# A change to a kernel

A Trainium2 kernel in raw Bass. Each change is traced through the code before it is run; then its result is given, and at the end why.

## The inputs

From the reference program:

~~~python
kernel_name = 'mk_perceiver_d1_seqx_r2_47e76e'
~~~

The reference program's inputs, by name, type and shape:

~~~text
x: float32 [8, 64, 512]
ctx_1024: float32 [8, 1601, 512]
L0_xattn_W_Q: float32 [512, 512]
L0_xattn_b_Q: float32 [512]
L0_xattn_W_K: float32 [512, 512]
L0_xattn_b_K: float32 [512]
L0_xattn_W_V: float32 [512, 512]
L0_xattn_b_V: float32 [512]
L0_xattn_W_O: float32 [512, 512]
L0_xattn_b_O: float32 [512]
L0_attn_Wq: float32 [512, 512]
L0_attn_Wk: float32 [512, 512]
L0_attn_Wv: float32 [512, 512]
L0_attn_lq1: float32 [16]
L0_attn_lq2: float32 [16]
L0_attn_lk1: float32 [16]
L0_attn_lk2: float32 [16]
L0_attn_Wo: float32 [512, 512]
L0_attn_bo: float32 [512]
L0_attn_ln1_g: float32 [512]
L0_attn_ln1_b: float32 [512]
L0_attn_ln2_g: float32 [512]
L0_attn_ln2_b: float32 [512]
L0_attn_W1: float32 [2048, 512]
L0_attn_b1: float32 [2048]
L0_attn_W2: float32 [512, 2048]
L0_attn_b2: float32 [512]
L0_ffn_gate_weight: float32 [32, 512]
L0_ffn_e_score_correction_bias: float32 [32]
L0_ffn_experts_gate_up: float32 [32, 512, 512]
L0_ffn_experts_down: float32 [32, 512, 256]
L0_ffn_shared_gate_w: float32 [512, 512]
L0_ffn_shared_up_w: float32 [512, 512]
L0_ffn_shared_down_w: float32 [512, 512]
~~~

## The kernel

This version passes the check below. Parts that the changes do not touch are left out, as marked.

~~~python
from contextlib import ExitStack
import numpy as np
import concourse.bass as bass
from concourse import mybir
F32 = mybir.dt.float32
F32R = mybir.dt.float32r
BF16 = mybir.dt.bfloat16
ALU = mybir.AluOpType
ACT = mybir.ActivationFunctionType
AX = mybir.AxisListType
P = 128
B, L, D = 8, 64, 512
S = 1601
T = B * L
# ... lines 15 to 21 left out
ST = -(-S // P)
LAST = S - (ST - 1) * P
NV = -(-ST // 2)
V_BANK = [6, 7, 6, 7, 6, 4, 5]
# ... lines 26 to 30 left out
E, I = 32, 256
# ... lines 32 to 40 left out
def mm3(nc, out, a_hi, a_lo, b_hi, b_lo, start, stop):
    nc.tensor.matmul(out, a_hi, b_hi, start=start, stop=False)
    nc.tensor.matmul(out, a_hi, b_lo, start=False, stop=False)
    return nc.tensor.matmul(out, a_lo, b_hi, start=False, stop=stop)
def queries_and_cross_attention(nc, a, keep):
    ident, ones, wkv_hi, wkv_lo, bk, bv, oT = (keep[n] for n in ("ident", "ones", "wkv_hi", "wkv_lo", "bk", "bv", "oT"))
    wkv_raw, c_hi, c_lo, c_raw, slab, x1, q, k, v, att, att2, small = (
        keep[n] for n in ("wkv_raw", "c_hi", "c_lo", "c_raw", "slab", "x1", "q", "k", "v", "att", "att2", "small"))
    signals = []
    with ExitStack() as ctx:
# ... lines 51 to 81 left out
        ps = ctx.enter_context(nc.psum_tensor("ps_x", [P, 8, 512], F32))
# ... lines 83 to 87 left out
        v_full, v_hi_done, v_lo_done = sem("x_v_full"), sem("x_v_hi_done"), sem("x_v_lo_done")
        sc_full, sc_kept = sem("x_sc_full"), sem("x_sc_kept")
# ... lines 90 to 92 left out
        pv_full, rsb_done, o_done = sem("x_pv_full"), sem("x_rsb_done"), sem("x_o_done")
# ... lines 94 to 113 left out
            return b // 2 - 1 if b >= 2 and b % 2 == 1 else None
        def ring(t):
            return slice(P * (t % 2), P * (t % 2) + P)
        qx_loaded, qw_loaded, ident_loaded, bq_loaded, bk_loaded, bv_loaded = (
            sem(f"q_{n}_loaded") for n in ("x", "w", "ident", "bq", "bk", "bv"))
        wkv_loaded = [sem(f"q_wkv_loaded{i}") for i in range(2)]
        ones_done, zeros_done, bqs_done = sem("q_ones_done"), sem("q_zeros_done"), sem("q_bqs_done")
        q_step, q_std_done, xn_done, tr_full = sem("q_step"), sem("q_std_done"), sem("q_xn_done"), sem("q_tr_full")
        xT_hi_done, xT_lo_done = sem("q_xT_hi_done"), sem("q_xT_lo_done")
        wq_hi_done, wq_lo_done, wkv_hi_done, wkv_lo_done = sem("q_wq_hi_done"), sem("q_wq_lo_done"), sem("q_wkv_hi_done"), sem("q_wkv_lo_done")
        q_full, q_hi_done, q_lo_done, q_stored = sem("q_full"), sem("q_hi_done"), sem("q_lo_done"), [sem(f"q_stored{i}") for i in range(2)]
        block = ctx.enter_context(nc.Block())
        scale = float(DK) ** -0.5
        def rows(st):
            return P if st < ST - 1 else LAST
        def tiles(t):
            return [st for st in (2 * t, 2 * t + 1) if st < ST]
        def chunk(n):
            return slice(CW * n, CW * n + CW)
        HALVES_AT = [(0, 1), (2, 3)] + [(i,) for i in range(4, 16)]
        KEY_BANKS = 3
# ... lines 135 to 140 stand in the diff
                sp.dma_start(c_raw[:, :, chunk(c)], a["ctxT"][NCH * b + c]).then_inc(c_loaded[c], 16)
            def load_queries(u, h):
                sp.wait_ge(q_stored[h], 32)
                for i in range(4):
                    r = slice(32 * i, 32 * i + 32)
                    sp.dma_start(f32(qbd[r, h].rearrange("p x g n -> p (x g) n")[:, :, 64 * (i % 2):64 * (i % 2) + 64]),
                                 a["q_dram"][h, r, :, L * (u // 2):L * (u // 2) + L]).then_inc(qbd_loaded[h], 16)
            def load_slab(t, w):
                if w == 0:
                    if t:
                        sp.wait_ge(red_done, 24 * t)
                elif w == 1:
                    sp.wait_ge(x1_full, t + 1)
                else:
                    sp.wait_ge(qkv_full, 3 * t + w - 1)
                sp.dma_start(slab[:], a["slabs"][w].rearrange("p k n -> p (k n)")).then_inc(slab_loaded, 16)
            def load_x(t):
                if t:
                    sp.wait_ge(x1_stored, 16 * t)
                    sp.wait_ge(w01_done, 2 * t)
                sp.dma_start(x1[:], a["x"][P * t:P * t + P]).then_inc(xt_loaded, 16)
# ... lines 162 to 168 left out
            def unit(b, h):
# ... lines 170 to 175 left out
                if h == 1 and b < B - 1:
# ... lines 177 to 179 left out
                if b < B - 1:
# ... lines 181 to 198 left out
            load_chunk(0, 3)
            sp.dma_start(wkv_raw[:, :, D:], a["w_qkv"][2]).then_inc(wkv_loaded[1], 16)
            sp.dma_start(bv[:], a["b_V"]).then_inc(bv_loaded, 16)
            sp.wait_ge(zeros_done, 1)
            for h in range(2):
                sp.wait_ge(q_lo_done, 2 * h + 2)
                for x, part in enumerate((q_hi, q_lo)):
                    sp.dma_start(a["q_dram"][h, :, 2 * x:2 * x + 2], f32(part[:, 2 * h:2 * h + 2])).then_inc(q_stored[h], 16)
            sp.wait_ge(q_stored[1], 32)
            for h in range(2):
                load_queries(h, h)
            sp.dma_start(small["lam4"][:], a["lambdas"].partition_broadcast(P)).then_inc(small_loaded, 16)
            sp.dma_start(small["cols1"][:], a["ln1"]).then_inc(small_loaded, 16)
            for b in range(B):
                unit(b, 0)
                unit(b, 1)
            sp.wait_ge(v_full, B * 14)
            for r, line in enumerate(keep["rows"]):
                sp.dma_start(line, a["rows"][r].partition_broadcast(P)).then_inc(keep["row_loaded"], 16)
            sp.wait_ge(x1_stored, 16 * (TT - 1))
            sp.dma_start(x1[:], a["x"][P * (TT - 1):]).then_inc(keep["x_loaded"], 16)
# ... lines 220 to 229 stand in the diff
        def _(pool):
            def split(b, c):
                pool.wait_ge(c_loaded[c], b * 16 + 16)
                if (b, c) != (0, 1):
                    nc.gpsimd.tensor_tensor(c_hi[:, :, chunk(c)], c_raw[:, :, chunk(c)],
                                            ones[:, 0:1].unsqueeze(2).to_broadcast([P, KD, CW]), ALU.mult).then_inc(split_hi, 1)
                pool.wait_ge(split_hi, b * 4 + (c + 1))
                nc.gpsimd.tensor_tensor(c_lo[:, :, chunk(c)], c_raw[:, :, chunk(c)], f32(c_hi[:, :, chunk(c)]),
                                        ALU.subtract).then_inc(split_done, 1)
            def add_bias(t):
                pool.wait_ge(o_done, 2 + 4 * (2 * t + 2))
                nc.gpsimd.tensor_tensor(oT[:, :, ring(t)], oT[:, :, ring(t)], bv[:].unsqueeze(2).to_broadcast([P, KD, P]),
                                        ALU.add).then_inc(o_biased, 1)
            def query_key(t, i):
                if i >= 2:
                    pool.wait_ge(red_done, 24 * t + i - 1)
                else:
                    pool.wait_ge(qkv_full, 3 * t + 3)
                    pool.wait_ge(qkv_done, 3 * t + 2)
                shape = [P, 2, 2 * H2, D2]
# ... lines 250 to 260 left out
            def attended(t, i):
# ... lines 262 to 264 left out
                elif i >= 2:
# ... lines 266 to 283 left out
            for b in range(B):
                t = tile_in(b)
                if t is not None:
# ... lines 287 to 292 left out
                    continue
# ... lines 294 to 297 left out
                if b < B - 1:
# ... lines 299 to 301 left out
                if b < B - 1:
# ... lines 303 to 310 left out
        def _(pe):
            def keys(b, h, n, half, unit_before=None):
                c, m = n // 2, n % 2
                if half == 0:
                    if b == 0 and h == 0 and n == 0:
                        pe.wait_ge(wkv_lo_done, 1)
                    if h == 0 and m == 0:
                        pe.wait_ge(split_done, b * 4 + (c + 1))
                    if n >= KEY_BANKS:
                        pe.wait_ge(k_lo_done, b * 16 + (8 * h + n - KEY_BANKS + 1))
                    elif unit_before is not None:
                        ub, uh = unit_before
                        pe.wait_ge(sc_kept, ub * 16 + (8 * uh + (8 if n == 2 else 7)))
                f = slice(P * (2 * h + m), P * (2 * h + m) + P)
                for k in (2 * half, 2 * half + 1):
                    ins = mm3(nc, ps[:, n % KEY_BANKS, 0:CW], wkv_hi[:, k, f], wkv_lo[:, k, f], c_hi[:, k, chunk(c)], c_lo[:, k, chunk(c)],
                              k == 0, k == KD - 1)
                if half == 1:
                    ins.then_inc(k_full, 1)
            def values(b, h, v):
                if (b, h, v) == (0, 0, 0):
                    pe.wait_ge(wkv_lo_done, 2)
# ... lines 333 to 338 stand in the diff
                    pe.wait_ge(o_done, b * 4 + (2 * h + v - 4))
                f = slice(D + 256 * h, D + 256 * h + 256)
                for st in tiles(v):
# ... lines 342 to 348 stand in the diff
                g, n = STEPS[i]
                if i == 0:
                    pe.wait_ge(k_lo_done, b * 16 + (8 * h + 8))
                    pe.wait_ge(qbd_loaded[h], b * 64 + 64)
                elif i == 1:
                    if b or h:
                        pe.wait_ge(rsb_done, b * 4 + 2 * h)
                    if h == 1 and tile_in(b) is not None:
                        pe.wait_ge(qkv_done, 3 * tile_in(b) + 1)
                    if h == 0 and tile_at(b) is not None:
                        pe.wait_ge(qkv_done, 3 * tile_at(b) + 3)
                else:
                    pe.wait_ge(sc_kept, b * 16 + (8 * h + i - 1))
                low = (slice(0, 64), slice(64, 128))
                out = [ps[:, 2 * (i % 2) + j, 0:CW] for j in range(2)]
                for j, r in enumerate(low):
                    mm3(nc, out[j], qbd[r, h, 0, g], qbd[r, h, 1, g], kT_hi[r, g, chunk(n)], kT_lo[r, g, chunk(n)],
                        True, True).then_inc(sc_full, 1)
            def sums(b, h, g):
                if g == 0:
                    pe.wait_ge(sc_kept, b * 16 + (8 * h + 8))
                else:
                    pe.wait_ge(rsb_done, b * 4 + (2 * h + 1))
                    if tile_in(b) is not None and h == 0:
                        pe.wait_ge(x1_done, tile_in(b) + 1)
                    if tile_in(b) is not None and h == 1:
                        pe.wait_ge(qkv_done, 3 * tile_in(b) + 2)
                pe.wait_ge(diag_done, b * 8 + (4 * h + 2 * g + 2))
                for j in range(2):
                    ins = nc.tensor.matmul(ps[:, 3, 256 * g + P * j:256 * g + P * j + P], ones[:], diag[:, g, j], start=True, stop=True)
                ins.then_inc(sums_full, 1)
# ... lines 380 to 386 stand in the diff
                    pe.wait_ge(exp_done, b * 8 + (4 * h + 2 * g + 2))
                for st in tiles(t):
                    r = rows(st)
                    for j in range(2):
                        c = 256 * (st % 2) + P * j
                        ins = nc.tensor.transpose(ps[0:r, 6 + n % 2, c:c + P], prob[:, 2 * g + j, P * st:P * st + r], ident[:])
                ins.then_inc(pT_full, 1)
# ... lines 394 to 400 stand in the diff
                for st in tiles(t):
                    r = rows(st)
                    for j in range(2):
                        ins = nc.tensor.matmul(ps[:, 4 + g, 256 * j:256 * j + 256], vv[0:r, st, 2 * g + j].rearrange("p l c -> p (l c)"),
                                               pT[0:r, n % 2, st % 2, j].rearrange("p l c -> p (l c)"),
                                               start=(st == 0 and j == 0), stop=(st == ST - 1 and j == 1))
                if t == NV - 1:
                    ins.then_inc(pv_full, 1)
            def select(b, h, g):
                pe.wait_ge(both_done, b * 4 + (2 * h + g + 1))
                for j in range(2):
                    ins = nc.tensor.matmul(ps[:, 4 + g, 0:P], sel[:, j], both[:, g, j], start=(j == 0), stop=(j == 1))
                ins.then_inc(o_full, 1)
            def attend(t):
                pe.wait_ge(slab_loaded, 64 * t + 16)
                pe.wait_ge(o_biased, t + 1)
                pe.wait_ge(row_loaded, 16 * t + 16)
                pe.wait_ge(rsb_done, 4 * (2 * t + 2) + 1)
                nc.tensor.matmul(ps[:, AUX], ones[0:1, :], row, start=True, stop=False)
                for g in range(KD):
                    ins = nc.tensor.matmul(ps[:, AUX], oT[:, g, ring(t)], slab[:, D * g:D * g + D], start=False, stop=(g == KD - 1))
                ins.then_inc(x1_full, 1)
            def turn_h(t):
                pe.wait_ge(h_done, t + 1)
                pe.wait_ge(rsb_done, 4 * (2 * t + 2) + 2)
                for g in range(KD):
                    ins = nc.tensor.transpose(ps[:, AUX, P * g:P * g + P], h_in[:, P * g:P * g + P], ident[:])
                ins.then_inc(hT_full, 1)
            def project(t, w):
                pe.wait_ge(hT_done, t + 1)
                pe.wait_ge(slab_loaded, 64 * t + 16 * (w + 2))
                if w:
                    pe.wait_ge(rsb_done, 4 * (2 * t + 2) + 2 + w)
                for g in range(KD):
                    ins = nc.tensor.matmul(ps[:, AUX], hT[:, g], slab[:, D * g:D * g + D], start=(g == 0), stop=(g == KD - 1))
                ins.then_inc(qkv_full, 1)
# ... lines 437 to 443 stand in the diff
                    if v == 1 and (b or h):
                        select(*((b, 0) if h else (b - 1, 1)), 1)
# ... lines 446 to 451 stand in the diff
                            keys(nb, nh, half // 2, half % 2, (b, h))
                        if (g, t) == (1, 3):
                            select(b, h, 0)
                        if t:
                            weigh(b, h, g, t - 1)
                        elif g:
                            weigh(b, h, 0, NV - 1)
                        if new is not None and (g, t) == (0, 4):
                            if h == 0:
                                attend(new)
                            else:
                                project(new, 1)
                        if new is not None and (g, t) == (1, 4):
                            if h == 0:
                                turn_h(new)
                            else:
                                project(new, 2)
                        if new is not None and (g, t) == (1, 6) and h == 0:
                            project(new, 0)
                weigh(b, h, 1, NV - 1)
            for n in range(8):
# ... lines 473 to 482 left out
                if n == 3:
                    pe.wait_ge(wq_lo_done, 1)
                    pe.wait_ge(xT_lo_done, KD)
                    for G in range(KD):
                        for k in range(KD):
                            ins = mm3(nc, ps[:, 4 + G], wq_hi[:, k, P * G:P * G + P], wq_lo[:, k, P * G:P * G + P],
                                      xnT_hi[:, k], xnT_lo[:, k], k == 0, k == KD - 1)
                        ins.then_inc(q_full, 1)
            for b in range(B):
                unit(b, 0, False)
                unit(b, 1, b == B - 1)
            select(B - 1, 1, 1)
        @block.scalar
        def _(act):
            def keys(b, h, n):
                c, m = n // 2, n % 2
                act.wait_ge(k_full, b * 16 + (8 * h + n + 1))
                nc.scalar.activation(kT_hi[:, m, chunk(c)], ps[:, n % KEY_BANKS, 0:CW], ACT.Identity,
                                     bias=bk[:, 2 * h + m:2 * h + m + 1]).then_inc(k_hi_done, 1)
            def values(b, h, v):
# ... lines 503 to 509 stand in the diff
                nc.scalar.activation(prob[:, p, 0:S], prob[:, p, 0:S], ACT.Exp, bias=nmax[:, p:p + 1],
                                     accum_out=psums[:, p:p + 1]).then_inc(exp_done, 1)
            def inverses(b, h, g):
                act.wait_ge(inv_done, b * 4 + (2 * h + g + 1))
                for j in range(2):
                    nc.scalar.activation(diag[:, g, j], ident[:], ACT.Copy, scale=rinv[:, 2 * g + j:2 * g + j + 1]
                                         ).then_inc(diag_done, 1)
            def turned(b, h, g, t):
                n = 7 * g + t
                act.wait_ge(pT_full, b * 28 + (14 * h + n + 1))
                w, r = len(tiles(t)), rows(2 * t)
                nc.scalar.copy(pT[0:r, n % 2, 0:w, :, 0].rearrange("p a j c -> p (a j) c"),
                               ps[0:r, 6 + n % 2, 0:256 * w].rearrange("p (a c) -> p a c", c=P)).then_inc(pT_hi_done, 1)
            def sums(b, h, g):
                act.wait_ge(sums_full, b * 4 + (2 * h + g + 1))
                act.wait_ge(o_done, b * 4 + (2 * h + g + 1))
                nc.scalar.copy(rsb[:, g], ps[:, 3, 256 * g:256 * g + 256]).then_inc(rsb_done, 1)
            def std_first(t):
                act.wait_ge(n_step, 5 * t + 5)
                nc.scalar.activation(small["std2"][:, :, t:t + 1], small["var2"][:, :, t:t + 1], ACT.Sqrt).then_inc(n_std_done, 1)
# ... lines 530 to 536 left out
                    ins = nc.scalar.activation(hT[:, g], ps[:, AUX, P * g:P * g + P], ACT.Identity, bias=small["cols1"][:, 1, g:g + 1],
                                               scale=small["cols1"][:, 0, g:g + 1])
                ins.then_inc(hT_done, 1)
            def query_key(t, w):
                act.wait_ge(qkv_full, 3 * t + w + 1)
                if t:
                    act.wait_ge(on_stored, 16 * t)
                nc.scalar.mul((q, k)[w].rearrange("p (c h) d -> p h d c", c=2), ps[:, AUX].rearrange("p (h d c) -> p h d c", h=H2, c=2),
                              (float(D2) ** -0.5, 1.0)[w]).then_inc(qkv_done, 1)
            def value(t):
                act.wait_ge(qkv_full, 3 * t + 3)
                if t:
                    act.wait_ge(ms_step, 3 * t)
                nc.scalar.copy(v.rearrange("p d h -> p h d"), ps[:, AUX].rearrange("p (h d) -> p h d", h=H2)).then_inc(qkv_done, 1)
            def head_exponentials(t):
                act.wait_ge(soft_step, 5 * t + 5)
                nc.scalar.activation(att[:], att[:], ACT.Exp).then_inc(exp_done2, 1)
            def unit(b, h, last):
                nb, nh = (b, 1) if h == 0 else (b + 1, 0)
                new, old = tile_in(b), tile_at(b)
                if h == 0 and old is not None:
# ... lines 558 to 564 stand in the diff
                    if (b, h, v) == (2, 0, 1):
                        act.wait_ge(lam_step, 2)
                        nc.scalar.activation(small["lexp"][:], small["lsum"][:], ACT.Exp).then_inc(lexp_done, 1)
                    if v in (3, 4):
                        exponentials(b, h, v - 3)
# ... lines 570 to 575 stand in the diff
                            inverses(b, h, t // 6)
                        for half in () if last else HALVES_AT[7 * g + t]:
                            if half % 2:
                                keys(nb, nh, half // 2)
                        if t == 3:
                            sums(b, h, g)
                        if new is not None and h == 0 and (g, t) == (1, 0):
                            std_first(new)
                            if new:
                                root(new - 1)
                        if new is not None and h == 0 and (g, t) == (1, 5):
                            turned_h(new)
                        if new is not None and h == 1 and (g, t) == (0, 5):
                            query_key(new, 1)
                        if last and (g, t) == (1, 5):
                            root(TT - 2)
            act.wait_ge(ones_done, 1)
            nc.scalar.activation(q_std[:], ones[:, 0:TT], ACT.Sqrt)
            act.wait_ge(wkv_loaded[0], 16)
            nc.scalar.copy(wkv_hi[:, :, 0:D], wkv_raw[:, :, 0:D]).then_inc(wkv_hi_done, 1)
            act.wait_ge(c_loaded[0], 16)
            nc.scalar.copy(c_hi[:, :, chunk(0)], c_raw[:, :, chunk(0)]).then_inc(split_hi, 1)
# ... lines 598 to 602 left out
            nc.scalar.copy(c_hi[:, :, chunk(1)], c_raw[:, :, chunk(1)]).then_inc(split_hi, 1)
# ... lines 604 to 609 left out
            for n in range(2, 4):
                keys(0, 0, n)
            act.wait_ge(bqs_done, 1)
            for G in range(KD):
                act.wait_ge(q_full, G + 1)
                nc.scalar.activation(q_hi[:, G], ps[:, 4 + G], ACT.Identity, bias=bqs[:, G:G + 1]).then_inc(q_hi_done, 1)
            act.wait_ge(wkv_loaded[1], 16)
            nc.scalar.copy(wkv_hi[:, :, D:], wkv_raw[:, :, D:]).then_inc(wkv_hi_done, 1)
            for n in range(4, 8):
                keys(0, 0, n)
            for b in range(B):
                unit(b, 0, False)
                unit(b, 1, b == B - 1)
        @block.vector
        def _(dve):
            def keys(b, h, n):
                c, m = n // 2, n % 2
                dve.wait_ge(k_hi_done, b * 16 + (8 * h + n + 1))
                nc.vector.scalar_tensor_tensor(kT_lo[:, m, chunk(c)], ps[:, n % KEY_BANKS, 0:CW], bk[:, 2 * h + m:2 * h + m + 1],
                                               f32(kT_hi[:, m, chunk(c)]), ALU.add, ALU.subtract).then_inc(k_lo_done, 1)
            def values(b, h, v):
# ... lines 631 to 637 stand in the diff
                g, n = STEPS[i]
                w = min(CW, S - CW * n)
                for j in range(2):
                    p = 2 * g + j
                    dve.wait_ge(sc_full, b * 32 + (16 * h + 2 * i + j + 1))
                    ins = nc.vector.tensor_scalar(prob[:, p, CW * n:CW * n + w], ps[:, 2 * (i % 2) + j, 0:w], 0.0, None, ALU.add, ALU.max,
                                                  accum_out=pmax[:, p, n:n + 1])
                ins.then_inc(sc_kept, 1)
                if n == NCH - 1:
                    dve.wait_ge(sc_kept, b * 16 + (8 * h + i + 1))
                    nc.vector.tensor_reduce(nmax[:, 2 * g:2 * g + 2], pmax[:, 2 * g:2 * g + 2], AX.X, ALU.max, negate=True
                                            ).then_inc(max_done, 1)
            def sums(b, h, g):
                dve.wait_ge(exp_done, b * 8 + (4 * h + 2 * g + 2))
                nc.vector.reciprocal(rinv[:, 2 * g:2 * g + 2], psums[:, 2 * g:2 * g + 2]).then_inc(inv_done, 1)
            def turned(b, h, g, t):
                n = 7 * g + t
                w, r = len(tiles(t)), rows(2 * t)
                dve.wait_ge(pT_hi_done, b * 28 + (14 * h + n + 1))
                nc.vector.tensor_tensor(pT[0:r, n % 2, 0:w, :, 1].rearrange("p a j c -> p (a j) c"),
                                        ps[0:r, 6 + n % 2, 0:256 * w].rearrange("p (a c) -> p a c", c=P),
# ... lines 659 to 664 left out
            def output(b, h, g):
                dve.wait_ge(rsb_done, b * 4 + (2 * h + g + 1))
                dve.wait_ge(o_full, b * 4 + (2 * h + g + 1))
                if b >= 4 and b % 2 == 0 and h == 0 and g == 0:
                    dve.wait_ge(x1_full, b // 2 - 1)
                for i in range(4):
                    rows_ = slice(32 * i, 32 * i + 32)
                    c = slice(64 * i, 64 * i + 64)
                    own = slice(64 * (i % 2), 64 * (i % 2) + 64)
                    ins = nc.vector.tensor_tensor(oT[rows_, 2 * h + g, L * (b % 4):L * (b % 4) + L], ps[rows_, 4 + g, own], rsb[rows_, g, c], ALU.mult)
                ins.then_inc(o_done, 1)
# ... lines 676 to 701 left out
            def reduce(t, n):
                i, out = (n, att) if n < 16 else (n - 16, o)
                width = 4 * H2 if n < 16 else 4 * D2
                dve.wait_ge(prod_done, 24 * t + n + 1)
                nc.vector.tensor_reduce(out[:, width * i:width * i + width],
                                        slab[:, 2 * D * (i % 2):2 * D * (i % 2) + 2 * D].rearrange("p (a d) -> p a d", d=D2), AX.X,
                                        ALU.add).then_inc(red_done, 1)
# ... lines 709 to 735 left out
                c = (1.0 - LAMBDA_INIT) ** -2
                nc.vector.tensor_scalar(small["mse"][:], small["ms"][:], c / (2 * D2), c * EPS, ALU.mult, ALU.add).then_inc(ms_step, 1)
            def root(t):
                dve.wait_ge(rms_done, t + 1)
                nc.vector.reciprocal(small["rrms"][:], small["rms"][:]).then_inc(ms_step, 1)
            def behind_values(b, h, v):
                t = tile_in(b)
                if t and h == 0 and v < 4:
                    reduce(t - 1, 20 + v)
                if t and h == 0 and v == 5:
                    mean_square(t - 1)
                t = tile_at(b)
                if t is None:
                    return
                if h == 0:
                    reduce(t, v)
                    return
                if v == 0:
                    row_max(t)
                if v == 1:
                    less_max(t)
                if v == 3:
                    row_sum(t)
                if b == B - 1 and v > 4:
                    reduce(t, 11 + v)
            def behind_turn(b, h, g, s):
                t = tile_in(b)
                if t is not None and h == 0:
                    if (g, s) == (0, 5):
                        tile_sum(t)
                    if (g, s) == (0, 6):
                        tile_variance(t)
                    if (g, s) == (1, 1):
                        if t:
                            root(t - 1)
                        tile_normed(t)
                t = tile_at(b)
                if t is None:
                    return
                n = 7 * g + s
                if h == 0:
                    if n < 9:
                        reduce(t, 7 + n)
                    if n == 9:
                        clean_low(t)
                    if n == 10:
                        clean_high(t)
                elif b < B - 1:
                    if n in (8, 9, 10, 12):
                        reduce(t, 16 + (0, 1, 2, None, 3)[n - 8])
                else:
                    if n in (1, 2, 4, 6, 8, 9):
                        reduce(t, 18 + (1, 2, 4, 6, 8, 9).index(n))
                    if n == 11:
                        mean_square(t)
                    if n == 13:
                        root(t)
            def lam_sums():
                dve.wait_ge(small_loaded, 32)
                nc.vector.tensor_tensor(small["lprod"][:], small["lam4"][:, 0:2], small["lam4"][:, 2:4], ALU.mult).then_inc(lam_step, 1)
                dve.wait_ge(lam_step, 1)
                nc.vector.tensor_reduce(small["lsum"][:], small["lprod"][:], AX.X, ALU.add).then_inc(lam_step, 1)
            def lam_value():
                dve.wait_ge(lexp_done, 1)
                nc.vector.tensor_tensor(small["ldif"][:], small["lexp"][:, 0:1], small["lexp"][:, 1:2], ALU.subtract).then_inc(lam_step, 1)
                dve.wait_ge(lam_step, 3)
                nc.vector.tensor_scalar(small["lam"][:], small["ldif"][:], LAMBDA_INIT, None, ALU.add).then_inc(lam_step, 1)
            def unit(b, h, last):
                nb, nh = (b, 1) if h == 0 else (b + 1, 0)
# ... lines 805 to 811 stand in the diff
                    behind_values(b, h, v)
                    for i in STEPS_BEHIND[v]:
                        scores(b, h, i)
                    if (b, h, v) == (1, 0, 1):
                        lam_sums()
                    if (b, h, v) == (2, 0, 6):
                        lam_value()
                sums(b, h, 0)
# ... lines 820 to 825 stand in the diff
                        if (g, t) == (0, 5):
                            sums(b, h, 1)
                        if (g, t) == (1, 1):
                            add_halves(b, h, 0)
                        if (g, t) == (1, 4):
                            output(b, h, 0)
                        behind_turn(b, h, g, t)
            nc.vector.memset(ones[:], 1.0).then_inc(ones_done, 1)
            dve.wait_ge(wkv_hi_done, 1)
            nc.vector.tensor_tensor(wkv_lo[:, :, 0:D], wkv_raw[:, :, 0:D], f32(wkv_hi[:, :, 0:D]), ALU.subtract).then_inc(wkv_lo_done, 1)
            dve.wait_ge(split_hi, 1)
            nc.vector.tensor_tensor(c_lo[:, :, chunk(0)], c_raw[:, :, chunk(0)], f32(c_hi[:, :, chunk(0)]), ALU.subtract).then_inc(split_done, 1)
            dve.wait_ge(qx_loaded, 16)
            for t in range(TT):
                ins = nc.vector.bn_stats(q_stats[:, t], xn[:, t])
            ins.then_inc(q_step, 1)
            dve.wait_ge(q_step, 1)
            for t in range(TT):
                ins = nc.vector.bn_aggr(q_mv[:, t], q_stats[:, t])
            ins.then_inc(q_step, 1)
            dve.wait_ge(q_step, 2)
# ... lines 847 to 853 left out
            dve.sem_inc(o_done, 2)
# ... lines 855 to 880 left out
            for b in range(B):
                unit(b, 0, False)
                unit(b, 1, b == B - 1)
            add_halves(B - 1, 1, 1)
            output(B - 1, 1, 1)
    nc.clear_and_free_semaphores(signals)
    nc.all_engine_barrier()
def last_head_and_feed_forward(nc, a, keep):
# ... lines 889 to 898 left out
    with ExitStack() as ctx:
# ... lines 900 to 916 left out
        ps = ctx.enter_context(nc.psum_tensor("ps_h", [P, 8, 512], F32))
# ... lines 918 to 948 left out
        def kind(n):
# ... lines 950 to 952 left out
        def multiply(eng, n, buffer):
            what, i = kind(n)
# ... lines 955 to 976 left out
        def _(pool):
            def product(n):
                if n not in by_pool:
                    return
                m = by_pool.index(n)
# ... lines 982 to 1025 left out
        def _(act):
# ... lines 1027 to 1073 left out
            for n in range(4 * FT):
                if n in (48, 52, 60):
                    std_third((48, 52, 60).index(n))
# ... lines 1077 to 1096 left out
        def _(dve):
            def reduce(n):
                what, i = kind(n)
                out, width = (att, 4 * H2) if what == "qk" else (o, 4 * D2)
                if n in by_pool:
                    m = by_pool.index(n)
                    summed = prod[:, m % NP]
                    dve.wait_ge(prod_done, m + 1)
                else:
                    m = by_vector.index(n)
                    summed = vprod[:, m % NPV]
                    if m >= NPV:
                        dve.wait_ge(red_done, by_vector[m - NPV] + 1)
                    operands_ready(dve, n)
                    multiply(nc.vector, n, summed).then_inc(vprod_done, 1)
                    dve.wait_ge(vprod_done, m + 1)
                nc.vector.tensor_reduce(out[:, width * i:width * i + width], summed.rearrange("p (a d) -> p a d", d=D2), AX.X,
                                        ALU.add).then_inc(red_done, 1)
# ... lines 1115 to 1175 left out
            for n in range(NQ):
                reduce(n)
# ... lines 1178 to 1204 left out
            for n in range(NQ, NQ + NA):
                reduce(n)
# ... lines 1207 to 1328 left out
def route_and_experts(nc, a, keep):
# ... lines 1330 to 1333 left out
    with ExitStack() as ctx:
# ... lines 1335 to 1373 left out
        gate, bias, before = sb("r_gate", [P, KD, E]), sb("r_bias", [P, E]), sb("r_before", [P, P])
# ... lines 1375 to 1390 left out
        ps = ctx.enter_context(nc.psum_tensor("ps_e", [P, 8, 512], F32))
# ... lines 1392 to 1442 left out
        def _(sp):
# ... lines 1444 to 1456 left out
            sp.dma_start(before[:], a["before"]).then_inc(b_loaded, 16)
# ... lines 1458 to 1522 left out
        def _(dve):
# ... lines 1524 to 1593 left out
            def first(n, values, top, gt, eq, cum, left, sel, width):
                for t in range(TT):
                    ins = nc.vector.max(top[:, t], values[:, t])
                link(ins)
                level = top[:, :, n - 1:n].to_broadcast([P, TT, width])
                nc.vector.tensor_tensor(gt[:], values[:], level, ALU.is_gt)
                link(nc.vector.tensor_tensor(eq[:], values[:], level, ALU.is_equal))
# ... lines 1601 to 1759 left out
        def _(pe):
# ... lines 1761 to 1776 left out
            def gate_up(i, r):
# ... lines 1778 to 1780 left out
                for g in range(KD):
                    c = slice(P * g, P * g + P)
                    ins = mm3(nc, ps[:, GU], xT_hi[:, r % 2, c], xT_lo[:, r % 2, c], gu_hi[:, r % 3, g], gu_lo[:, b, g],
# ... lines 1784 to 1835 left out
            for t in range(TT):
# ... lines 1837 to 1839 left out
                ins = nc.tensor.matmul(ps[:, 1, c], before[:], esel[:, t], start=(t == 0), stop=True)
# ... lines 1841 to 1892 left out
INPUTS = ("x", "identity", "b_Q", "b_K", "b_V", "w_qkv", "ctxT", "slabs", "rows", "ln1", "ln2", "b1", "lambdas",
          "gateT", "e_bias", "before", "slot", "token", "shared", "w_gu", "w_dn")
def build(nc, a):
    a["q_dram"] = nc.dram_tensor("q_dram", (2, P, 4, T), F32, kind="Internal").ap()
    a["xm_dram"] = nc.dram_tensor("xm_dram", (P + T, D), F32, kind="Internal").ap()
    for n, tiles in (("x1", TT - 1), ("on", TT - 2)):
        a[n + "_dram"] = nc.dram_tensor(n + "_dram", (P * tiles, D), F32, kind="Internal").ap()
    for i in range(2):
        a[f"acc{i}"] = nc.dram_tensor(f"acc{i}", (T + P, D), F32, kind="Internal").ap()
    with ExitStack() as ctx:
# ... lines 1903 to 1906 left out
        with ExitStack() as own:
# ... lines 1908 to 1911 left out
            keep["c_hi"] = sb(own, "c_hi", [P, KD, SP_], F32R)
# ... lines 1913 to 1944 left out
def _layout(i):
    x, h, f = (lambda n: i["L0_xattn_" + n]), (lambda n: i["L0_attn_" + n]), (lambda n: i["L0_ffn_" + n])
    ctx = np.zeros((B, SP_, D), np.float32)
# ... lines 1948 to 1959 left out
    return {
# ... lines 1961 to 1964 left out
        "ctxT": np.ascontiguousarray(ctx.reshape(B, NCH, CW, KD, P).transpose(0, 1, 4, 3, 2)).reshape(B * NCH, P, KD, CW),
# ... lines 1966 to 1973 left out
        "before": np.triu(np.ones((P, P), np.float32), 1),
# ... lines 1975 to 1980 left out
def kernel(**inputs):
# ... lines 1982 to 1985 left out
    args = {n: nc.dram_tensor(n, arrays[n].shape, F32, kind="ExternalInput").ap() for n in INPUTS}
    args["out"] = nc.dram_tensor("out", (T, D), F32, kind="ExternalOutput").ap()
    build(nc, args)
    result = run_bass_kernel_spmd(nc, [{n: np.ascontiguousarray(v) for n, v in arrays.items()}], core_ids=[0])
    return result.results[0]["out"].reshape(B, L, D)
~~~

## The check

Each version is built for the chip and then run in the instruction-level simulator with its race detector on. The run must end, and the outputs must be finite and agree with the reference within bounds. A version can fail by a data race, a semaphore race, a deadlock, NaN or inf, wrong values, a read of memory that it has not written, or a refusal by the build. The simulator fills memory that was never written with NaN and refuses most reads of bytes that still belong to an earlier tile.

## Change 1, to the kernel above

~~~diff
--- before.py
+++ after.py
@@ -135,6 +135,12 @@
         STEPS = [(g, n) for g in range(2) for n in range(NCH)]
         STEPS_BEHIND = [(0, 1), (), (2, 3), (), (4, 5), (6, 7), ()]
         freed_by = (2, 4, 5, NV)
+        END = (B - 1, 1)
+        END_ORDER = [("v", 0), ("s", 0), ("s", 1), ("s", 2), ("s", 3), ("v", 1), ("s", 4), ("s", 5), ("v", 2), ("s", 6), ("s", 7)]
+        END_VALUE = {0: 3, 1: 4, 2: 5, 3: 6}
+        END_BANK = [6, 7, 6, 0, 1, 2, 0]
+        def value_bank(b, h, v):
+            return END_BANK[v] if (b, h) == END else V_BANK[v]
         @block.sync
         def _(sp):
             def load_chunk(b, c):
@@ -220,10 +226,10 @@
             sp.dma_start(keep["x1_in"], a["x1_dram"].rearrange("(t p) d -> p t d", p=P)).then_inc(keep["tiles_loaded"], 16)
             sp.wait_ge(on_stored, 16 * (TT - 2))
             sp.dma_start(keep["on_in"], a["on_dram"].rearrange("(t p) d -> p t d", p=P)).then_inc(keep["tiles_loaded"], 16)
-            for s in (1, 2):
+            for s in (4, 1, 2):
                 sp.dma_start(keep["slabs"][s], a["slabs"][s]).then_inc(keep["w_loaded"][s], 16)
             sp.wait_ge(red_done, 24 * (TT - 1))
-            for s in (0, 4, 3, 5, 6, 7, 8):
+            for s in (0, 3, 5, 6, 7, 8):
                 place = slab[:].rearrange("p (k n) -> p k n", k=KD) if s == 0 else keep["slabs"][s]
                 sp.dma_start(place, a["slabs"][s]).then_inc(keep["w_loaded"][s], 16)
         @block.gpsimd
@@ -333,6 +339,10 @@
                     pe.wait_ge(q_lo_done, KD)
                 if v < 2:
                     pe.wait_ge(pT_lo_done, b * 28 + (14 * h + 13 + v))
+                elif (b, h) == END and v > 2:
+                    pe.wait_ge(sc_kept, b * 16 + (8 * h + (7 if v < 5 else 8)))
+                    if v == 6:
+                        pe.wait_ge(v_lo_done, b * 14 + (7 * h + 4))
                 elif v < 5:
                     pe.wait_ge(v_lo_done, b * 14 + (7 * h + v - 1))
                 else:
@@ -342,7 +352,7 @@
                     r = rows(st)
                     for k in range(KD):
                         s = slice(P * st, P * st + r)
-                        ins = mm3(nc, ps[0:r, V_BANK[v], 256 * (st % 2):256 * (st % 2) + 256], c_hi[:, k, s],
+                        ins = mm3(nc, ps[0:r, value_bank(b, h, v), 256 * (st % 2):256 * (st % 2) + 256], c_hi[:, k, s],
                                   c_lo[:, k, s], wkv_hi[:, k, f], wkv_lo[:, k, f], k == 0, k == KD - 1)
                 ins.then_inc(v_full, 1)
             def scores(b, h, i):
@@ -380,7 +390,7 @@
             def turn(b, h, g, t):
                 n = 7 * g + t
                 if n < 2:
-                    pe.wait_ge(v_lo_done, b * 14 + (7 * h + 5 - n))
+                    pe.wait_ge(v_lo_done, b * 14 + (7 * h + (5 if (b, h) != END else 3) - n))
                 else:
                     pe.wait_ge(pT_lo_done, b * 28 + (14 * h + 14 + n - 1))
                 if t == 0:
@@ -394,7 +404,11 @@
             def weigh(b, h, g, t):
                 n = 7 * g + t
                 pe.wait_ge(pT_lo_done, b * 28 + (14 * h + 14 + n + 1))
-                if t == 0:
+                if (b, h) == END and g == 0:
+                    pe.wait_ge(v_lo_done, b * 14 + (7 * h + t + 1))
+                if (b, h) == END and t == 0:
+                    pe.wait_ge(o_done, b * 4 + (2 * h + 1 + g))
+                elif t == 0:
                     pe.wait_ge(v_lo_done, b * 14 + (7 * h + 6 + g))
                 if g == 0 and t == NV - 1:
                     pe.wait_ge(v_lo_done, b * 14 + (7 * h + 7))
@@ -437,7 +451,14 @@
             def unit(b, h, last):
                 nb, nh = (b, 1) if h == 0 else (b + 1, 0)
                 new = tile_in(b)
-                for v in range(NV):
+                for kind, n in END_ORDER if last else ():
+                    if kind == "v":
+                        values(b, h, n)
+                    else:
+                        scores(b, h, n)
+                    if (kind, n) == ("v", 1):
+                        select(b, 0, 1)
+                for v in () if last else range(NV):
                     values(b, h, v)
                     for i in STEPS_BEHIND[v]:
                         scores(b, h, i)
@@ -446,6 +467,8 @@
                 for g in range(2):
                     for t in range(NV):
                         turn(b, h, g, t)
+                        if last and g == 0 and t in END_VALUE:
+                            values(b, h, END_VALUE[t])
                         if t == 2:
                             sums(b, h, g)
                         for half in () if last else HALVES_AT[7 * g + t]:
@@ -503,7 +526,7 @@
                 act.wait_ge(v_full, b * 14 + (7 * h + v + 1))
                 w, r = len(tiles(v)), rows(2 * v)
                 nc.scalar.copy(vv[0:r, 2 * v:2 * v + w, :, 0].rearrange("p a j c -> p (a j) c"),
-                               ps[0:r, V_BANK[v], 0:256 * w].rearrange("p (a c) -> p a c", c=64)).then_inc(v_hi_done, 1)
+                               ps[0:r, value_bank(b, h, v), 0:256 * w].rearrange("p (a c) -> p a c", c=64)).then_inc(v_hi_done, 1)
             def exponentials(b, h, p):
                 if p % 2 == 0:
                     act.wait_ge(max_done, b * 4 + (2 * h + p // 2 + 1))
@@ -558,7 +581,14 @@
                     value(old)
                 if h == 1 and new is not None:
                     query_key(new, 0)
-                for v in range(NV):
+                if last:
+                    values(b, h, 0)
+                    values(b, h, 1)
+                    exponentials(b, h, 0)
+                    values(b, h, 2)
+                    exponentials(b, h, 1)
+                    head_exponentials(old)
+                for v in () if last else range(NV):
                     values(b, h, v)
                     if v == 2 and h == 1 and old is not None:
                         head_exponentials(old)
@@ -570,6 +600,8 @@
                 for g in range(2):
                     for t in range(NV):
                         turned(b, h, g, t)
+                        if last and g == 0 and t in END_VALUE:
+                            values(b, h, END_VALUE[t])
                         if (g, t) in ((0, 1), (0, 3)):
                             exponentials(b, h, 2 + t // 2)
                         if (g, t) in ((0, 0), (0, 6)):
@@ -631,7 +663,7 @@
                 w, r = len(tiles(v)), rows(2 * v)
                 dve.wait_ge(v_hi_done, b * 14 + (7 * h + v + 1))
                 nc.vector.tensor_tensor(vv[0:r, 2 * v:2 * v + w, :, 1].rearrange("p a j c -> p (a j) c"),
-                                        ps[0:r, V_BANK[v], 0:256 * w].rearrange("p (a c) -> p a c", c=64),
+                                        ps[0:r, value_bank(b, h, v), 0:256 * w].rearrange("p (a c) -> p a c", c=64),
                                         f32(vv[0:r, 2 * v:2 * v + w, :, 0].rearrange("p a j c -> p (a j) c")),
                                         ALU.subtract).then_inc(v_lo_done, 1)
             def scores(b, h, i):
@@ -805,7 +837,15 @@
                 before = (b, 0) if h else (b - 1, 1)
                 if b or h:
                     add_halves(*before, 1)
-                for v in range(NV):
+                for kind, n in END_ORDER if last else ():
+                    if kind == "s":
+                        scores(b, h, n)
+                        continue
+                    values(b, h, n)
+                    if n == 1:
+                        output(*before, 1)
+                    behind_values(b, h, n)
+                for v in () if last else range(NV):
                     values(b, h, v)
                     if v == 1 and (b or h):
                         output(*before, 1)
@@ -820,6 +860,9 @@
                 for g in range(2):
                     for t in range(NV):
                         turned(b, h, g, t)
+                        if last and g == 0 and t in END_VALUE:
+                            values(b, h, END_VALUE[t])
+                            behind_values(b, h, END_VALUE[t])
                         for half in () if last else HALVES_AT[7 * g + t]:
                             if half % 2:
                                 keys(nb, nh, half // 2)
~~~

### Trace

1. The diff, in order.
- Constants: `END = (B - 1, 1)`, `END_ORDER`, `END_VALUE = {0: 3, 1: 4, 2: 5, 3: 6}`, `END_BANK = [6, 7, 6, 0, 1, 2, 0]`, `value_bank`.
- SP tail: slab 4 is loaded before slabs 1 and 2, ahead of the `red_done` wait.
- PE `values`: bank through `value_bank`; for END and v > 2, waits on `sc_kept` and, at v = 6, `v_lo_done`.
- PE `turn`: n < 2 waits for 3 - n instead of 5 - n. PE `weigh`: per-t `v_lo_done` waits, and `o_done` at t == 0.
- PE `unit`: END uses `END_ORDER`, then values 3..6 after turns 0..3 of g = 0.
- ACT `values` bank; ACT `unit` order: values 0, 1, exp 0, values 2, exp 1, `head_exponentials`; values 3..6 after `turned`.
- DVE `values` bank; DVE `unit` order likewise, with `behind_values` for 3..6 moved after `turned` 0..3.

2. Banks for END values. END is (7, 1), NV = 7. Scores write `2 * (i % 2) + j`: even i in banks 0, 1, odd i in 2, 3. v = 3 (bank 0) and v = 4 (bank 1) wait for `sc_kept` 112 + 8 + 7 = 127, so step 6, the last even one, is evacuated. v = 5 (bank 2) waits for 128, so step 7 is out. v = 6 reuses bank 0 and waits `v_lo_done` 98 + 7 + 4 = 109, the fourth value tile of this unit, v = 3. All four are covered, and no next-unit keys exist since `HALVES_AT` is skipped when `last`.

3. Do turns 0 and 1 collide with values in banks 6 and 7? Turn 0 (bank 6) waits for +3, i.e. value tile 2, the last in bank 6. Turn 1 (bank 7) waits for +2, tile 1. Values 3..6 avoid both banks, so the ring of `turn` is free.

4. Can `weigh` overwrite bank 4 or 5 while an output reads it? `o_done` starts with `dve.sem_inc(o_done, 2)`, so output (b, h, g) brings it to 2 + 4b + 2h + g + 1. For END, g = 0 the wait is 28 + 2 + 1 = 31, reached by output (7, 0, 0), the last reader of bank 4. For g = 1 it is 32, output (7, 0, 1), bank 5. The counts match.

5. Are the value tiles present when weighed? At g = 0, weigh t waits `v_lo_done` 105 + t + 1. PE issues values 3 after turn 0, long before weigh 3. At g = 1 all seven were awaited at g = 0. `vv` is not read early. Could values 3, writing `vv`, disturb weighs of unit (7, 0)? Those precede END's matmuls on PE, and the Trainium skill's TensorE page says matmuls complete in program order, so a `v_full` increment implies they are finished.

6. The front part across queues. PE: v0, s0..s3, v1, select(7, 0, 1), s4, s5, v2, s6, s7. DVE: values 0, s0..s3, values 1, output(7, 0, 1), s4, s5, values 2, s6, s7. ACT: values 0, 1, then exp 0 waiting for the max after s3. DVE's output waits for select, which PE issues before s4; select waits for `both_done`, from `add_halves(*before, 1)` at the head of the DVE unit. No circle here.

7. Head softmax. `less_max(t)` still runs at `behind_values` v = 1, before s4. ACT reaches `head_exponentials(old)` after exp 1, and DVE's `row_sum` comes at v = 3, after `turned` 0. ACT's head exponential precedes its turned 0, so that is forward order.

8. The other work in `behind_values`: `if b == B - 1 and v > 4: reduce(t, 11 + v)`. With `tile_at(7)` = 7 // 2 - 1 = 2, v = 5 gives reduce(2, 16) and v = 6 gives reduce(2, 17). These now run after `turned` t = 2 and t = 3. But `behind_turn` for b = 7, h = 1 was not changed: `if n in (1, 2, 4, 6, 8, 9): reduce(t, 18 + ...index(n))`. Running the DVE loop for g = 0:
- t = 0: turned, values 3, `row_sum`; n = 0 gives no reduce.
- t = 1: turned, values 4, behind_values 4 (nothing); n = 1 gives reduce(2, 18).
- t = 2: turned, values 5, reduce(2, 16); then n = 2, reduce(2, 19).
- t = 3: turned, values 6, reduce(2, 17).
The order is 18, 16, 19, 17, where it used to be 16, 17, 18, 19.

9. Does reduce(2, 18) have what it needs before 16? It waits `dve.wait_ge(prod_done, 24 * t + n + 1)` = 67, meaning products 0..18 of tile 2. Each product goes into one of two slab halves, `2 * D * (i % 2)`. Product 18 shares half 0 with product 16, which must be reduced first. Pool's `query_key` shows the protocol: `if i >= 2: pool.wait_ge(red_done, 24 * t + i - 1)`. `attended` has the same branch `elif i >= 2:`, its body left out; since product 18 overwrites product 16's half, the wait has to be for reduce 16, count 48 + 17 = 65. At that point reduces 0..15 of tile 2 have run (0..6 in values, 7..15 in `behind_turn` n < 9, all in h = 0), so `red_done` is 64.

10. The circle: DVE sits at `prod_done` >= 67 for reduce 18; Pool sits before product 18 for `red_done` >= 65; only a further reduce supplies that, but reduce 18 itself waits for product 18, and reduce 16 lies behind reduce 18 on the DVE queue. DVE's later `turned` 2 never runs, so PE halts on `pT_lo_done`, and ACT follows. Every schedule meets this, since waits and order are static. Were the hidden wait absent, product 18 could overwrite 16 unreduced; a race would then result, but the two-half buffer argues for the wait.

11. Remaining place: SP's earlier load of slab 4. Where `keep["slabs"][4]` lies is in lines left out, so its overlap is not decidable; it follows `on_stored` 16 * (TT - 2). The hang does not depend on it.

12. Weighing: bank moves, `o_done` and `v_lo_done` counts hold. The moved `behind_values(5)` and `(6)` put reduces 16 and 17 behind reduce 18, with a two-slot product buffer. That is certain on every schedule, against an undecidable slab placement. The forecast is a deadlock between the vector and Pool queues in unit (7, 1), around `turned` t = 1.

Verdict before the run: it deadlocks (chance of passing: 4 in 100).

### Result

The version deadlocked.

~~~text
DeadlockException: Deadlock detected!
simulate(): machine quiescent with 34 timeline(s) still parked — deadlock:
  core 0 I-11844: parked on SemWait { wait: SyncWait { sync_type: semaphore, id: 162, ant_name: Some("t_prod_done"), wait_mode: sem_ge_imm, wait_value: Some(67), wait_reg: None }, receive_overhead_ns: 7 }
  core 0 I-292: parked on SemWait { wait: SyncWait { sync_type: semaphore, id: 163, ant_name: Some("t_red_done"), wait_mode: sem_ge_imm, wait_value: Some(72), wait_reg: None }, receive_overhead_ns: 0 }
  core 0 I-595: parked on SemWait { wait: SyncWait { sync_type: semaphore, id: 163, ant_name: Some("t_red_done"), wait_mode: sem_ge_imm, wait_value: Some(65), wait_reg: None }, receive_overhead_ns: 35 }
[cut]
~~~

## Trying a fix

Steps 8 to 10 found it: `t_prod_done` 67 is DVE before reduce(2, 18), and `t_red_done` 65 is likely Pool before product 18; 72 is SP's tail wait. Reduces 18 to 23 must start after reduces 16 and 17. Moving their turn numbers keeps the late value tiles.

~~~diff
--- before.py
+++ after.py
@@ -817,6 +817,6 @@
                         reduce(t, 16 + (0, 1, 2, None, 3)[n - 8])
                 else:
-                    if n in (1, 2, 4, 6, 8, 9):
-                        reduce(t, 18 + (1, 2, 4, 6, 8, 9).index(n))
+                    if n in (4, 5, 6, 7, 8, 9):
+                        reduce(t, 18 + (4, 5, 6, 7, 8, 9).index(n))
                     if n == 11:
                         mean_square(t)
~~~

Reduces 16 and 17 now run at turns 2 and 3, then 18 to 23 at turns 4 to 9, before `mean_square` at 11, so each half of the slab is freed in the order in which the products fill it. The count stays 72. What remains open is the early load of slab 4, whose place is left out, and hidden Pool waits; the bank and value counts hold as traced, so a pass is more likely. Chance of passing: 82 in 100.

The patched version passed the check.

The pass confirms that running reduces 16 to 23 in order ends the hang, and the simulator reported no race or wrong value; the patched version was not run on a chip. It cures the fault. Reduces 18 to 21 start at later turns, which gives up some of their spread among turns 1 to 6. Another place to mend is `reduce(t, 11 + v)`, issued from the moved calls. That Pool waits before product 18 remains an inference from left-out lines.

## Why change 1 failed

A wait is never met if the increment that it needs stands behind it on its own queue, or depends, through a wait on another queue, on one that does. Here reduce n may wait for product n only if reduce n - 2, which frees that product's half of the slab, comes earlier on the vector queue. The rule comes from the code's static waits and from the Trainium skill's TensorE page, which gives the vector engine a strict FIFO queue. A chip would hang too (not run).

In the passing kernel all seven `behind_values` calls of unit (7, 1) preceded its turns, so reduces 16 and 17 came first and `behind_turn` could start at 18 from turn 1.

The trace in hindsight. Steps 8 to 10 decided it and hold: the order, the two counts and the circle match the message.

Step 9 inferred the Pool wait from `elif i >= 2:`, whose body is left out; the parked wait bears it out. The value `tile_at(7)` = 2 rested on left-out lines too, and the wait that the message gives for `t_prod_done` confirms it.

Step 11 left open the early load of slab 4. The patched version keeps that load and passes in the simulator, as it keeps the new banks and `o_done` waits of steps 2 to 5. No run on a chip shows either.

To carry over. When calls that carry side work are moved later on an in-order queue, list the indices of that work together with the unmoved calls that continue the sequence. Check that the release of entry n - 2, for which a two-slot producer waits, still stands before the consumer's wait for entry n.
